# State-space read-out: where the two states of each chunk are summed before the PSUM accumulation

A Trainium2 kernel in raw Bass, reviewed for correctness before it was run.

## The reference

~~~python
import numpy as np
import jax
import jax.numpy as jnp
def _softmax(x, axis=-1):
    return jax.nn.softmax(x, axis=axis)
def _gelu(x):
    return jax.nn.gelu(x, approximate=True)
def _silu(x):
    return jax.nn.silu(x)
def _sigmoid(x):
    return jax.nn.sigmoid(x)
def _layernorm(x, axis=-1, eps=1e-05):
    m = jnp.mean(x, axis=axis, keepdims=True)
    v = jnp.var(x, axis=axis, keepdims=True)
    return (x - m) / jnp.sqrt(v + eps)
def _scatter_add(tgt, idx, src, axis=0):
    return tgt.at[idx].add(src)
def _segment_sum(src, seg, n):
    return jax.ops.segment_sum(src, seg, n)
kernel_name = 'mk_early_fusion_d2_tok_img1024_r4_dbd7f9'
def setup_inputs(seed: int=0):
    np.random.seed(seed)
    _w = jnp.asarray
    def _rec_inputs():
        import jax
        import jax.numpy as jnp
        _rk = jax.random.key(seed)
        x = -0.00016672 + 0.999947 * jax.random.normal(jax.random.fold_in(_rk, 1), (16, 96, 96, 3), jnp.float32)
        txt = -0.000115308 + 1.00019 * jax.random.normal(jax.random.fold_in(_rk, 2), (16, 77, 256), jnp.float32)
        return (x, txt)
    x, txt = _rec_inputs()
    def _L0_tok_setup():
        import jax, jax.numpy as jnp
        import numpy as np
        P = 16
        E = 256
        def patchify(images, patch_size):
            B, H, W, C = images.shape
            hp, wp = (H // patch_size, W // patch_size)
            x = images.reshape(B, hp, patch_size, wp, patch_size, C)
            x = x.transpose(0, 1, 3, 2, 4, 5)
            return x.reshape(B, hp * wp, patch_size * patch_size * C)
        key = jax.random.key(seed)
        k_img, k_w, k_b, k_pos = jax.random.split(key, 4)
        B, H, W, C = (64, 96, 96, 3)
        patch_dim = P * P * C
        patch_count = H // P * (W // P)
        images = jax.random.normal(k_img, (B, H, W, C), dtype=jnp.float32)
        W_proj = jax.random.normal(k_w, (E, patch_dim), dtype=jnp.float32) * patch_dim ** (-0.5)
        b_proj = jax.random.normal(k_b, (E,), dtype=jnp.float32) * 0.02
        pos_emb = jax.random.normal(k_pos, (patch_count, E), dtype=jnp.float32) * 0.02
        return {'images': images, 'W_proj': W_proj, 'b_proj': b_proj, 'pos_emb': pos_emb}
    _L0_tok_all = _L0_tok_setup()
    _L0_tok_in = {k: v for k, v in _L0_tok_all.items() if k in ('W_proj', 'b_proj', 'pos_emb')}
    del _L0_tok_all
    def _L0_attn_setup():
        import jax, jax.numpy as jnp
        import numpy as np
        B, S, D, H = (2, 512, 256, 16)
        HD = D // H
        key = jax.random.key(seed)
        k0, k1, k2 = jax.random.split(key, 3)
        return {'x': jax.random.normal(k0, (B, S, D), jnp.float32), 'qkv_w': jax.random.normal(k1, (D, 3 * D), jnp.float32) / np.sqrt(D).astype(np.float32), 'qkv_b': jnp.zeros((3 * D,), jnp.float32), 'out_w': jax.random.normal(k2, (D, D), jnp.float32) / np.sqrt(D).astype(np.float32), 'out_b': jnp.zeros((D,), jnp.float32)}
    _L0_attn_all = _L0_attn_setup()
    _L0_attn_in = {k: v for k, v in _L0_attn_all.items() if k in ('qkv_w', 'qkv_b', 'out_w', 'out_b')}
    del _L0_attn_all
    def _L0_ffn_setup():
        import jax, jax.numpy as jnp
        import numpy as np
        B, T, C, H, E = (1, 64, 256, 512, 8)
        STD = 0.02
        key = jax.random.key(seed)
        ks = jax.random.split(key, 8)
        f32 = jnp.float32
        return {'x': jax.random.normal(ks[0], (B, T, C), f32), 'up': jax.random.normal(ks[1], (E, H, C), f32) * STD, 'gate': jax.random.normal(ks[2], (E, H, C), f32) * STD, 'down': jax.random.normal(ks[3], (E, C, H), f32) * STD, 'router': jax.random.normal(ks[4], (E, C), f32) * STD, 'w_up_s': jax.random.normal(ks[5], (H, C), f32) * STD, 'w_gate_s': jax.random.normal(ks[6], (H, C), f32) * STD, 'w_down_s': jax.random.normal(ks[7], (C, H), f32) * STD}
    _L0_ffn_all = _L0_ffn_setup()
    _L0_ffn_in = {k: v for k, v in _L0_ffn_all.items() if k in ('up', 'gate', 'down', 'router', 'w_up_s', 'w_gate_s', 'w_down_s')}
    del _L0_ffn_all
    def _L1_attn_setup():
        import jax, jax.numpy as jnp
        import numpy as np
        EMBED = 256
        DSTATE = 16
        DCONV = 4
        DTRANK = 64
        B = 2
        T = 512
        key = jax.random.key(seed)
        ks = jax.random.split(key, 8)
        def w(k, shape, s=0.02):
            return jax.random.normal(k, shape, dtype=jnp.float32) * s
        return dict(x=jax.random.normal(ks[0], (B, T, EMBED), dtype=jnp.float32), in_proj_w=w(ks[1], (2 * EMBED, EMBED)), in_proj_b=jnp.zeros((2 * EMBED,), jnp.float32), conv_w=w(ks[2], (EMBED, 1, DCONV)), conv_b=jnp.zeros((EMBED,), jnp.float32), x_proj_w=w(ks[3], (DTRANK + 2 * DSTATE, EMBED)), x_proj_b=jnp.zeros((DTRANK + 2 * DSTATE,), jnp.float32), dt_proj_w=w(ks[4], (EMBED, DTRANK)), dt_proj_b=jnp.zeros((EMBED,), jnp.float32), A_log=jnp.log(jnp.arange(1, DSTATE + 1, dtype=jnp.float32))[None, :], D_param=jnp.ones((EMBED,), jnp.float32), out_proj_w=w(ks[5], (EMBED, EMBED)), out_proj_b=jnp.zeros((EMBED,), jnp.float32), skip_proj_w=w(ks[6], (EMBED, EMBED)), skip_proj_b=jnp.zeros((EMBED,), jnp.float32))
    _L1_attn_all = _L1_attn_setup()
    _L1_attn_in = {k: v for k, v in _L1_attn_all.items() if k in ('in_proj_w', 'in_proj_b', 'conv_w', 'conv_b', 'x_proj_w', 'x_proj_b', 'dt_proj_w', 'dt_proj_b', 'A_log', 'D_param', 'out_proj_w', 'out_proj_b', 'skip_proj_w', 'skip_proj_b')}
    del _L1_attn_all
    def _L1_ffn_setup():
        import jax, jax.numpy as jnp
        import numpy as np
        QMAX = 127.0
        def _ste_round(v):
            return v + jax.lax.stop_gradient(jnp.round(v) - v)
        def _act_fake_quant(x, clip_factor):
            scale = jax.nn.sigmoid(clip_factor) * jnp.max(jnp.abs(x)) / QMAX
            return jnp.clip(_ste_round(x / scale), -QMAX - 1.0, QMAX) * scale
        def _weight_fake_quant(w):
            scale = jnp.max(jnp.abs(w), axis=1, keepdims=True) / QMAX
            return jnp.clip(_ste_round(w / scale), -QMAX - 1.0, QMAX) * scale
        key = jax.random.key(seed)
        k1, k2, k3, k4 = jax.random.split(key, 4)
        B, S, H, I = (8, 2048, 256, 704)
        return {'x': jax.random.normal(k1, (B, S, H), dtype=jnp.float32), 'clip_x': jnp.full((1,), 4.0, dtype=jnp.float32), 'clip_down': jnp.full((1,), 4.0, dtype=jnp.float32), 'w_gate': jax.random.normal(k2, (I, H), dtype=jnp.float32) * 0.02, 'w_up': jax.random.normal(k3, (I, H), dtype=jnp.float32) * 0.02, 'w_down': jax.random.normal(k4, (H, I), dtype=jnp.float32) * 0.02}
    _L1_ffn_all = _L1_ffn_setup()
    _L1_ffn_in = {k: v for k, v in _L1_ffn_all.items() if k in ('clip_x', 'clip_down', 'w_gate', 'w_up', 'w_down')}
    del _L1_ffn_all
    return {'x': x, 'txt': txt, 'L0_tok_W_proj': _L0_tok_in['W_proj'], 'L0_tok_b_proj': _L0_tok_in['b_proj'], 'L0_tok_pos_emb': _L0_tok_in['pos_emb'], 'L0_attn_qkv_w': _L0_attn_in['qkv_w'], 'L0_attn_qkv_b': _L0_attn_in['qkv_b'], 'L0_attn_out_w': _L0_attn_in['out_w'], 'L0_attn_out_b': _L0_attn_in['out_b'], 'L0_ffn_up': _L0_ffn_in['up'], 'L0_ffn_gate': _L0_ffn_in['gate'], 'L0_ffn_down': _L0_ffn_in['down'], 'L0_ffn_router': _L0_ffn_in['router'], 'L0_ffn_w_up_s': _L0_ffn_in['w_up_s'], 'L0_ffn_w_gate_s': _L0_ffn_in['w_gate_s'], 'L0_ffn_w_down_s': _L0_ffn_in['w_down_s'], 'L1_attn_in_proj_w': _L1_attn_in['in_proj_w'], 'L1_attn_in_proj_b': _L1_attn_in['in_proj_b'], 'L1_attn_conv_w': _L1_attn_in['conv_w'], 'L1_attn_conv_b': _L1_attn_in['conv_b'], 'L1_attn_x_proj_w': _L1_attn_in['x_proj_w'], 'L1_attn_x_proj_b': _L1_attn_in['x_proj_b'], 'L1_attn_dt_proj_w': _L1_attn_in['dt_proj_w'], 'L1_attn_dt_proj_b': _L1_attn_in['dt_proj_b'], 'L1_attn_A_log': _L1_attn_in['A_log'], 'L1_attn_D_param': _L1_attn_in['D_param'], 'L1_attn_out_proj_w': _L1_attn_in['out_proj_w'], 'L1_attn_out_proj_b': _L1_attn_in['out_proj_b'], 'L1_attn_skip_proj_w': _L1_attn_in['skip_proj_w'], 'L1_attn_skip_proj_b': _L1_attn_in['skip_proj_b'], 'L1_ffn_clip_x': _L1_ffn_in['clip_x'], 'L1_ffn_clip_down': _L1_ffn_in['clip_down'], 'L1_ffn_w_gate': _L1_ffn_in['w_gate'], 'L1_ffn_w_up': _L1_ffn_in['w_up'], 'L1_ffn_w_down': _L1_ffn_in['w_down']}
def reference(x, txt, L0_tok_W_proj, L0_tok_b_proj, L0_tok_pos_emb, L0_attn_qkv_w, L0_attn_qkv_b, L0_attn_out_w, L0_attn_out_b, L0_ffn_up, L0_ffn_gate, L0_ffn_down, L0_ffn_router, L0_ffn_w_up_s, L0_ffn_w_gate_s, L0_ffn_w_down_s, L1_attn_in_proj_w, L1_attn_in_proj_b, L1_attn_conv_w, L1_attn_conv_b, L1_attn_x_proj_w, L1_attn_x_proj_b, L1_attn_dt_proj_w, L1_attn_dt_proj_b, L1_attn_A_log, L1_attn_D_param, L1_attn_out_proj_w, L1_attn_out_proj_b, L1_attn_skip_proj_w, L1_attn_skip_proj_b, L1_ffn_clip_x, L1_ffn_clip_down, L1_ffn_w_gate, L1_ffn_w_up, L1_ffn_w_down):
    import jax
    import jax.numpy as jnp
    def _L0_tok_ref(images, W_proj, b_proj, pos_emb):
        import jax, jax.numpy as jnp
        import numpy as np
        P = 16
        E = 256
        def patchify(images, patch_size):
            B, H, W, C = images.shape
            hp, wp = (H // patch_size, W // patch_size)
            x = images.reshape(B, hp, patch_size, wp, patch_size, C)
            x = x.transpose(0, 1, 3, 2, 4, 5)
            return x.reshape(B, hp * wp, patch_size * patch_size * C)
        patches = patchify(images, P)
        out = jnp.einsum('bnd,ed->bne', patches, W_proj) + b_proj + pos_emb[None, :, :]
        return out
    def _L0_attn_ref(x, qkv_w, qkv_b, out_w, out_b):
        import jax, jax.numpy as jnp
        import numpy as np
        B, S, D, H = (2, 512, 256, 16)
        HD = D // H
        b, s, d = x.shape
        h, hd = (H, d // H)
        scale = 1.0 / np.sqrt(hd).astype(np.float32)
        qkv = (x @ qkv_w + qkv_b).reshape(b, s, 3, h, hd)
        q, k, v = (qkv[:, :, 0], qkv[:, :, 1], qkv[:, :, 2])
        logits = jnp.einsum('bqhd,bkhd->bhqk', q, k)
        causal_mask = jnp.triu(jnp.ones((s, s), bool), 1)
        logits = jnp.where(causal_mask, -jnp.inf, logits) * scale
        att = jax.nn.softmax(logits, axis=-1)
        out = jnp.einsum('bhqk,bkhd->bqhd', att, v).reshape(b, s, d)
        return out @ out_w + out_b
    def _L0_ffn_ref(x, up, gate, down, router, w_up_s, w_gate_s, w_down_s):
        import jax, jax.numpy as jnp
        import numpy as np
        B, T, C, H, E = (1, 64, 256, 512, 8)
        STD = 0.02
        b, t, c = x.shape
        x_ = x.reshape(b * t, c)
        logits = x_ @ router.T
        idx = jnp.argmax(logits, axis=-1)
        onehot = jax.nn.one_hot(idx, router.shape[0], dtype=x.dtype)
        u = jnp.einsum('bc,ehc->ebh', x_, up)
        g = jnp.einsum('bc,ehc->ebh', x_, gate)
        h = jax.nn.silu(g) * u
        ye = jnp.einsum('ebh,ech->ebc', h, down)
        y = jnp.einsum('ebc,be->bc', ye, onehot)
        ys = jax.nn.silu(x_ @ w_gate_s.T) * (x_ @ w_up_s.T) @ w_down_s.T
        return (y + ys).reshape(b, t, c)
    def _L1_attn_ref(x, in_proj_w, in_proj_b, conv_w, conv_b, x_proj_w, x_proj_b, dt_proj_w, dt_proj_b, A_log, D_param, out_proj_w, out_proj_b, skip_proj_w, skip_proj_b):
        import jax, jax.numpy as jnp
        import numpy as np
        EMBED = 256
        DSTATE = 16
        DCONV = 4
        DTRANK = 64
        B = 2
        T = 512
        Bsz, Tlen, Dm = x.shape
        xr = x @ in_proj_w.T + in_proj_b
        x_in, res = jnp.split(xr, 2, axis=-1)
        xc = jax.lax.conv_general_dilated(x_in.transpose(0, 2, 1), conv_w, (1,), [(DCONV - 1, 0)], dimension_numbers=('NCH', 'OIH', 'NCH'), feature_group_count=Dm)
        xc = (xc + conv_b[None, :, None]).transpose(0, 2, 1)
        xc = jax.nn.silu(xc)
        ssm = xc @ x_proj_w.T + x_proj_b
        delta, Bp, Cp = jnp.split(ssm, [DTRANK, DTRANK + DSTATE], axis=-1)
        delta = jax.nn.softplus(delta @ dt_proj_w.T + dt_proj_b)
        A = -jnp.exp(A_log)
        dA = jnp.exp(delta[..., None] * A)
        dBu = delta[..., None] * Bp[:, :, None, :] * xc[..., None]
        def op(l, r):
            Ai, Bi = l
            Aj, Bj = r
            return (Aj * Ai, Bj + Aj * Bi)
        _, ys = jax.lax.associative_scan(op, (dA, dBu), axis=1)
        y = (ys * Cp[:, :, None, :]).sum(-1)
        y = y + xc * D_param
        y = y * jax.nn.silu(res)
        return y @ out_proj_w.T + out_proj_b + (x @ skip_proj_w.T + skip_proj_b)
    def _L1_ffn_ref(x, clip_x, clip_down, w_gate, w_up, w_down):
        import jax, jax.numpy as jnp
        import numpy as np
        QMAX = 127.0
        def _ste_round(v):
            return v + jax.lax.stop_gradient(jnp.round(v) - v)
        def _act_fake_quant(x, clip_factor):
            scale = jax.nn.sigmoid(clip_factor) * jnp.max(jnp.abs(x)) / QMAX
            return jnp.clip(_ste_round(x / scale), -QMAX - 1.0, QMAX) * scale
        def _weight_fake_quant(w):
            scale = jnp.max(jnp.abs(w), axis=1, keepdims=True) / QMAX
            return jnp.clip(_ste_round(w / scale), -QMAX - 1.0, QMAX) * scale
        xq = _act_fake_quant(x, clip_x[0])
        gate = jnp.einsum('bsh,ih->bsi', xq, _weight_fake_quant(w_gate))
        up = jnp.einsum('bsh,ih->bsi', xq, _weight_fake_quant(w_up))
        h = _act_fake_quant(jax.nn.silu(gate) * up, clip_down[0])
        return jnp.einsum('bsi,hi->bsh', h, _weight_fake_quant(w_down))
    h = _L0_tok_ref(x, L0_tok_W_proj, L0_tok_b_proj, L0_tok_pos_emb)
    h = jnp.concatenate([h, txt], axis=1)
    h = h + _L0_attn_ref(_layernorm(h, axis=-1), L0_attn_qkv_w, L0_attn_qkv_b, L0_attn_out_w, L0_attn_out_b)
    h = h + _L0_ffn_ref(_layernorm(h, axis=-1), L0_ffn_up, L0_ffn_gate, L0_ffn_down, L0_ffn_router, L0_ffn_w_up_s, L0_ffn_w_gate_s, L0_ffn_w_down_s)
    h = h + _L1_attn_ref(_layernorm(h, axis=-1), L1_attn_in_proj_w, L1_attn_in_proj_b, L1_attn_conv_w, L1_attn_conv_b, L1_attn_x_proj_w, L1_attn_x_proj_b, L1_attn_dt_proj_w, L1_attn_dt_proj_b, L1_attn_A_log, L1_attn_D_param, L1_attn_out_proj_w, L1_attn_out_proj_b, L1_attn_skip_proj_w, L1_attn_skip_proj_b)
    h = h + _L1_ffn_ref(_layernorm(h, axis=-1), L1_ffn_clip_x, L1_ffn_clip_down, L1_ffn_w_gate, L1_ffn_w_up, L1_ffn_w_down)
    return h
_drawn_inputs = setup_inputs
def setup_inputs(seed=0):
    import zlib
    import numpy as np
    out = dict(_drawn_inputs(seed))
    spreads = {'L0_attn_qkv_b': (0.0, 0.1),
     'L0_attn_out_b': (0.0, 0.1),
     'L1_attn_in_proj_b': (0.0, 0.8),
     'L1_attn_conv_b': (0.0, 0.8),
     'L1_attn_x_proj_b': (0.0, 0.8),
     'L1_attn_dt_proj_b': (0.0, 0.8),
     'L1_attn_D_param': (1.0, 0.6),
     'L1_attn_out_proj_b': (0.0, 0.8),
     'L1_attn_skip_proj_b': (0.0, 0.8)}
    factors = {'L0_tok_b_proj': 2.856,
     'L0_tok_pos_emb': 4.069,
     'L1_attn_in_proj_w': 8.0,
     'L1_attn_conv_w': 8.0,
     'L1_attn_x_proj_w': 8.0,
     'L1_attn_dt_proj_w': 8.0,
     'L1_attn_A_log': 8.0,
     'L1_attn_out_proj_w': 8.0,
     'L1_attn_skip_proj_w': 8.0,
     'L1_ffn_w_gate': 8.0,
     'L1_ffn_w_up': 8.0,
     'L1_ffn_w_down': 8.0}
    for name, (base, spread) in spreads.items():
        noise = np.random.default_rng([zlib.crc32(name.encode()), seed]).standard_normal(out[name].shape)
        drawn = base * np.exp(spread * noise) if base else spread * noise
        out[name] = jnp.asarray(drawn.astype(out[name].dtype))
    for name, factor in factors.items():
        out[name] = (out[name] * factor).astype(out[name].dtype)
    return out
~~~

## The kernel before

This version passed the check below.

Parts that the change does not touch are left out, as marked.

~~~python
from contextlib import ExitStack
import numpy as np
import concourse.bass as bass
from concourse import mybir
F32 = mybir.dt.float32
BF16 = mybir.dt.bfloat16
I32 = mybir.dt.int32
ALU = mybir.AluOpType
ACT = mybir.ActivationFunctionType
AX = mybir.AxisListType
P = 128
B, IMG, TXT, D = 16, 36, 77, 256
S = IMG + TXT
SROWS = S // 16 * 16
ATTN_LOADS = 10
T = B * S
KT = D // P
PATCH = 768
PK = PATCH // P
HEADS, HD = 16, 16
QUADS = HEADS // 4
HT8 = P // HD
EXPERTS, HID = 8, 512
HT = HID // P
EPS = 1e-5
LN_OPS, LN_VAR = 11, 7
CHOICE_OPS = 6
WORK = 9472
NEG = -1e30
UP, GATE, DOWN, EW = 0, KT * HID, 2 * KT * HID, 2 * KT * HID + HT * D
STATES, TAPS, RANK = 16, 4, 64
GB = 2
GROUPS = B // GB
N = GB * S
CHUNKS = STATES // 2
FFN, FT, FP = 704, 8, 88
QMAX = 127.0
ROUND = 1.5 * 2.0 ** 23
S4 = S + S % 2
PAIRED = (6, 7)
AT_CONV, AT_SILU, AT_RANK, AT_RANK_OUT, AT_DT, AT_SOFTPLUS, AT_STEPS = 0, 2, 2, 3, 3, 4, 5
AT_GATE, AT_OUT, AT_RESID = 0, 1, 2
AT_NORMALISE, AT_TURN, AT_IN, AT_PAD = 4, 5, 6, 7
OPENING = 1
AT_SKIP = 4
FIRST_SEQS, OTHER_SEQS = slice(0, 2 * GB), slice(2 * GB, B)
BUT_ONE_SEQS, ONE_SEQ = slice(0, B - 1), slice(B - 1, B)
ROUTER_BANKS = (0, 1, 3, 4)
TAIL_SEQS = 4
EARLY_SEQS, LAST_SEQS = slice(0, B - GB), slice(B - GB, B)
FG = 4
ETILE = 128
ETILES = (T + EXPERTS * (ETILE - 1)) // ETILE
SLOTS = ETILES * ETILE
C_ID, C_MQ, C_MK, C_UP = 0, 128, 128 + S, 128 + 2 * S
C_REP = C_UP + S
C_E8 = C_REP + 32
C_K128 = C_E8 + EXPERTS
NK128 = (T + ETILE - 1) // ETILE
C_TILE = C_K128 + NK128
C_RES = C_TILE + ETILES
C_RES8 = C_RES + EXPERTS * B
NCONST = C_RES8 + EXPERTS
class Seq:
    def __init__(self, eng, sem, base=0):
        self.eng, self.sem, self.base, self.n = eng, sem, base, 0
    def done(self, instruction):
        instruction.then_inc(self.sem, 1)
        self.n += 1
    def wait(self):
# ... lines 71 to 74 left out
def build(nc, a, out):
    ctx = ExitStack()
    with ctx:
        def sb(name, shape, dt=F32):
            return ctx.enter_context(nc.sbuf_tensor(name, shape, dt))
        def sem(name):
            return ctx.enter_context(nc.semaphore(name))
        ps = ctx.enter_context(nc.psum_tensor("ps", [P, 8, 512], F32))
# ... lines 83 to 96 left out
        work = sb("work", [P, WORK])
        ident = const[:, C_ID:C_ID + P]
        def psb(bank):
            return ps[:, bank, :].bitcast(BF16)
        def decay_ps(n):
            return ps[:, 4 + n, 0:KT * N].rearrange("p (q s) -> p q s", s=S)
        def view(store, at, shape, parts=P):
            n = int(np.prod(shape))
            v = store[0:parts, at:at + n]
            if len(shape) > 1:
                names = "abcd"[:len(shape)]
                v = v.rearrange(f"p ({' '.join(names)}) -> p {' '.join(names)}", **{k: s for k, s in zip(names[1:], shape[1:])})
            return v
# ... lines 110 to 184 left out
        slots_in = nc.dram_tensor("slots_in", (SLOTS, D), F32).ap()
        slots_out = nc.dram_tensor("slots_out", (SLOTS, D), F32).ap()
# ... lines 187 to 202 left out
        c_rows = [nc.dram_tensor(f"c_rows{n}", (STATES, N), F32).ap() for n in range(2)]
# ... lines 204 to 288 left out
        y_ps, yT_ready, ssm_ps, resid3_ready = sem("y_ps"), sem("yT_ready"), sem("ssm_ps"), sem("resid3_ready")
        pair_ready, decay_zero = sem("pair_ready"), sem("decay_zero")
        patch_in = [sem(f"patch_in{n}") for n in range(PK // 2)]
        clip_in, ffn_d_in = sem("clip_in"), sem("ffn_d_in")
# ... lines 293 to 306 left out
        def _(sp):
# ... lines 308 to 354 left out
            for j in (ETILES - 2, ETILES - 1):
                store_tile(j, j % 2)
            for g in range(GROUPS):
                par = g % 2
                sp.wait_ge(proj_ready, 4 * g + 2)
                sp.dma_start(c_rows[par], bc[STATES:2 * STATES, :]).then_inc(c_out, 16)
                sp.wait_ge(c_out, 16 * (g + 1))
                if g >= 2:
                    sp.wait_ge(read_ready, CHUNKS * (g - 1) + 2)
                sp.dma_start(c_all[par], c_rows[par].unsqueeze(0).broadcast_to([P, STATES, N])).then_inc(c_in[par], 16)
            for n in range(B // 2):
# ... lines 366 to 369 left out
        def pool_attention(pool):
# ... lines 371 to 375 left out
            def add_bias(b):
                pool.wait_ge(xn_ready, b + 1)
                pool.wait_ge(qz_ready, 2 * b + 2)
                pool.tensor_tensor(resid[:, b, :], resid[:, b, :], o_b, ALU.add).then_inc(bias_added, 1)
                pool.wait_ge(bias_added, b + 1)
            pool.wait_ge(attn_in, ATTN_LOADS * 16)
# ... lines 382 to 385 left out
        def pool_ffn(pool):
            pool.sem_inc(hid_odd, 2)
            with pool.Fori(0, FG) as g:
                for m in range(1, FT, 2):
                    pool.wait_ge(fgate_ready, g * FT + m + 1)
                    pool.wait_ge(fup_ready, g * (FT // 2) + m // 2 + 3)
                    pool.tensor_tensor(hid[:, m, bass.ds(g * 4 * S, 4 * S)], f_up[m // 2 % 2], f_gate[m % 4], ALU.mult).then_inc(hid_odd, 1)
            for b in range(B):
                pool.wait_ge(fy_ready, b + 1)
                pool.tensor_tensor(resid[:, b, :], resid[:, b, :], answer_f[b % 2], ALU.add).then_inc(final_ready, 1)
        def pool_ssm(pool):
            def split(g, par):
                pool.wait_ge(proj_ready, 4 * g + 4)
                mid, low = slice(32, 64), slice(64, 96)
                pool.tensor_tensor(bc_rest[low, :], bc[low, :], bc_hi[low, :], ALU.subtract).then_inc(bc_step, 1)
                pool.tensor_tensor(bc_mid[low, :], bc[low, :], bc_hi[low, :], ALU.subtract).then_inc(bc_step, 1)
                pool.tensor_tensor(bc3[par][mid, :], bc[mid, :], bc_hi[mid, :], ALU.subtract).then_inc(bc3_ready, 1)
                pool.wait_ge(bc_step, 2 * g + 2)
                pool.tensor_tensor(bc3[par][low, :], bc_rest[low, :], bc_mid[low, :], ALU.subtract).then_inc(bc3_ready, 1)
            def step(g, par, c_loads, more=True):
                for c in range(CHUNKS):
                    k = g * CHUNKS + c
                    kp = c % 2
                    if more and c == 5:
                        pool.wait_ge(read_ready, k + 2)
                        split(g + 1, 1 - par)
                        pool.wait_ge(bc3_ready, 2 * g + 4)
                    if c == 0:
                        pool.wait_ge(c_in[par], c_loads)
                    pool.wait_ge(state_ready, 2 * k + 4)
                    pool.wait_ge(read_used, k + 1)
                    pool.tensor_tensor(read[kp], state[kp], c_all[par][:, 2 * c:2 * c + 2, :].unsqueeze(2).broadcast_to([P, 2, KT, N]), ALU.mult)\
                        .then_inc(read_ready, 1)
            pool.wait_ge(pads_zero, 1)
            for done in gathered:
                pool.wait_ge(done, 64)
            split(0, 0)
            pool.wait_ge(bc3_ready, 2)
            step(0, 0, 16)
            with pool.Fori(0, (GROUPS - 2) // 2) as i:
                for half in range(2):
                    step(2 * i + 1 + half, 1 - half, 16 * i + 16 + 16 * half)
            step(GROUPS - 1, 1, 16 * (GROUPS // 2), more=False)
        @block.gpsimd
        def _(pool):
            pool.memset(zero, 0.0).then_inc(zero_set, 1)
            pool.memset(onesf[:, :], 1.0).then_inc(pool_set, 1)
            pool.memset(round_at[:, 0:1], ROUND).then_inc(pool_set, 1)
            pool.memset(round_at[:, 1:2], -ROUND).then_inc(pool_set, 1)
            pool.memset(ones2[:, :], 1.0).then_inc(pool_set, 1)
            pool.memset(negmax, 0.0).then_inc(pool_set, 1)
            pool.memset(vh, 1.0).then_inc(pool_set, 1)
            pool_attention(pool)
            pool.wait_ge(slots_zeroed, 16)
            pool.wait_ge(slots_ready, 1)
            pool.wait_ge(xn2_ready, B)
            for b in range(B):
                pool.indirect_dma_start(slots_in, bass.IndirectOffsetOnAxis(ap=slot[:, b:b + 1], axis=0), xn2[:, b, :], None).then_inc(scattered, 16)
            pool.wait_ge(scattered, 16 * B)
            pool.wait_ge(wqT_ps, 2 * FT)
            pool.wait_ge(ey_ps, ETILES)
            pool.memset(xpad, 0.0).then_inc(pads_zero, 1)
            for par in range(2):
                pool.wait_ge(ey_out[par], 16 * (ETILES // 2))
# ... lines 450 to 496 left out
        def act_tokens(act):
            for pair in range(B // 2):
                act.wait_ge(tokback_ps, pair + 1)
                act.activation(resid[0:IMG, 2 * pair:2 * pair + 2, :],
                               ps[0:IMG, 4 + pair % 4, :].rearrange("p (b d) -> p b d", b=2), ACT.Copy).then_inc(img_ready, 1)
        def act_router(act):
            for b in range(B):
# ... lines 504 to 553 left out
        def act_ffn(act):
# ... lines 555 to 573 left out
            with act.Fori(0, FG // 2) as turn:
                for m2 in range(2 * FT):
# ... lines 576 to 578 left out
                    act.wait_ge(fgate_ps, g * FT + m + 1)
                    act.wait_ge((hid_even, hid_odd)[m % 2], before)
                    act.activation(f_gate[pair], ps[0:FP, 2 * pair, 0:4 * S], ACT.Silu, scale=gscale[:, m:m + 1]).then_inc(fgate_ready, 1)
                    if m % 2 == 1:
                        act.wait_ge(fup_ps, g * FT + m + 1)
                        act.activation(f_up[m // 2 % 2], ps[0:FP, 2 * pair + 1, 0:4 * S], ACT.Copy, scale=uscale[:, m:m + 1]).then_inc(fup_ready, 1)
            act.wait_ge(fscale_ready, 3)
            def round_hid(piece):
# ... lines 587 to 596 left out
        def act_ssm(act):
# ... lines 598 to 634 left out
            def decays(g, c, par, first=False):
# ... lines 636 to 638 left out
                for n in range(2):
                    if not first:
                        act.wait_ge(state_ready, 2 * k + n + 1)
                    act.activation(decay_ps(n)[:, :, 1:], delta[par].rearrange("p k (b s) -> p (k b) s", b=GB)[:, :, 1:],
                                   ACT.Exp, scale=a_neg[:, 2 * c + n:2 * c + n + 1]).then_inc(decay_ready, 1)
            def step(g, par, more=True, before=True, turn_next=True):
                for c in range(CHUNKS):
                    if c < CHUNKS - 1:
# ... lines 647 to 716 left out
        def dve_tokens(dve):
            dve.wait_ge(const_in, 16)
            dve.tensor_copy(identb[:, :], ident).then_inc(cast_done, 1)
            for m, c in ((mask_q, C_MQ), (mask_k, C_MK)):
                dve.tensor_copy(m[:, :], const[0:S, c:c + S]).then_inc(cast_done, 1)
# ... lines 722 to 724 left out
            for m in range(KT):
                dve.tensor_scalar(pos[:, m, :], pos[:, m, :], tok_bias[:, m:m + 1], None, ALU.add).then_inc(cast_done, 1)
            dve.wait_ge(cast_done, 5 + KT)
            for m in range(KT):
                for c in range(2):
                    dve.wait_ge(tok_ps, 2 * m + c + 1)
                    h = B // 2 * IMG
                    dve.tensor_tensor(tokT[:, m, c * h:(c + 1) * h].rearrange("p (b n) -> p b n", n=IMG),
                                      ps[:, 2 * m + c, 0:h].rearrange("p (b n) -> p b n", n=IMG),
                                      pos[:, m, :].unsqueeze(1).broadcast_to([P, B // 2, IMG]), ALU.add).then_inc(tokT_ready, 1)
            dve.wait_ge(txt_in, 16)
            for b in range(B):
# ... lines 737 to 739 left out
        def dve_attention(dve):
# ... lines 741 to 747 left out
            def values(b):
                dve.wait_ge(v_ps, b + 1)
                dve.tensor_tensor(vh[:, :, 0:HD], ps[0:S, 0, 0:D].rearrange("p (h e) -> p h e", h=HEADS),
                                  v_b.rearrange("p (h e) -> p h e", h=HEADS), ALU.add).then_inc(v_ready, 1)
            def maxima(b):
                for r in range(QUADS):
# ... lines 754 to 771 left out
            def add_resid(b):
                dve.wait_ge(oproj_ps, b + 1)
                dve.wait_ge(bias_added, b + 1)
                dve.tensor_tensor(resid[:, b, :], ps[0:S, 2, 0:D], resid[:, b, :], ALU.add).then_inc(resid1_ready, 1)
                dve.wait_ge(resid1_ready, b + 1)
                dve.bn_stats(stats[:, b, :], resid[:, b, :]).then_inc(stats_done, 1)
# ... lines 778 to 850 left out
        def dve_shared(dve):
            def group(g):
# ... lines 853 to 857 left out
                for pair in range(2):
                    dve.wait_ge(sdown_ps, 2 * g + pair + 1)
                    r = resid[:, bass.ds(4 * g + 2 * pair, 2), :]
                    dve.tensor_tensor(r, ps[0:S, pair, :].rearrange("p (b d) -> p b d", b=2), r, ALU.add).then_inc(sresid_ready, 1)
            group(0)
            dve_slots(dve)
# ... lines 864 to 929 left out
        def dve_ffn(dve):
# ... lines 931 to 967 left out
            def products_and_maxima(g, last=False):
                for m in range(0, FT, 2):
                    if m + 4 < FT:
                        product(g, m + 4)
                    elif not last:
                        product(g + 1, m + 4 - FT)
                    greatest(g, m)
# ... lines 975 to 984 left out
            for k in range(KT):
                dve.tensor_scalar(diag_d[:, k, :], ident, dcol[:, k:k + 1], None, ALU.mult).then_inc(dscale_ready, 1)
            dve.wait_ge(dscaleT_ps, 1)
            q.step(dve.tensor_copy(dscale, ps[:, 6, 0:D]))
# ... lines 989 to 1005 left out
        def dve_ssm_tables(dve):
# ... lines 1007 to 1009 left out
            for m in range(KT):
                for t in range(TAPS):
                    dve.tensor_scalar(conv_diag[:, m, t, :], ident, conv_w[:, m, t:t + 1], None, ALU.mult).then_inc(diag_done, 1)
                dve.tensor_scalar(d_diag[:, m, :], ident, d_par[:, m:m + 1], None, ALU.mult).then_inc(diag_done, 1)
            dve.tensor_copy(pick, const[0:96, C_REP:C_REP + 32].unsqueeze(2).broadcast_to([96, 32, P])).then_inc(pick_done, 1)
        def dve_ssm(dve):
            def add_answers(seqs):
                for b in range(seqs.start, seqs.stop):
                    dve.wait_ge(gathered[b // 4], 64)
                    dve.tensor_tensor(resid[:, b, :], resid[:, b, :], xn2[:, b, :], ALU.add).then_inc(resid2_ready, 1)
                    dve.wait_ge(resid2_ready, b + 1)
                    dve.bn_stats(stats[:, b, :], resid[:, b, :]).then_inc(stats_done, 1)
                dve.wait_ge(stats_done, 2 * B + seqs.stop)
            dve_weights_down(dve)
            add_answers(FIRST_SEQS)
            dve_layernorm(dve, 3, FIRST_SEQS)
            for counted in (state_ready, read_ready, read_used, drive_ready):
                dve.sem_inc(counted, 2)
            dve.sem_inc(yT_ready, 1)
            def normalise(g):
                for r in range(GB):
                    b = GB * g + r
                    dve.tensor_scalar(xn3[r], resid[:, b, :], mean[:, bass.ds(b, 1)], rstd[:, bass.ds(b, 1)],
                                      ALU.subtract, ALU.mult).then_inc(xn3_ready, 1)
            def steps(g, par):
                dve.wait_ge(softplus_ready, g + 1)
                dve.wait_ge(xc_ready, KT * g + KT)
                dve.tensor_tensor(delta[par], sp_relu, sp_abs, ALU.add).then_inc(delta_ready, 1)
                dve.wait_ge(delta_ready, g + 1)
                dve.tensor_tensor(dx[par], delta[par], xc[par], ALU.mult).then_inc(dx_ready, 1)
            def chunk(g, c, par):
                k, kp = g * CHUNKS + c, c % 2
                dve.wait_ge(b_ps, k + 1)
                if c == 0:
                    dve.wait_ge(dx_ready, g + 1)
                dve.tensor_tensor(drive[kp], dx[par].unsqueeze(1).broadcast_to([P, 2, KT, N]),
                                  ps[:, 2 + kp, 0:2 * N].rearrange("p (n s) -> p n s", n=2).unsqueeze(2).broadcast_to([P, 2, KT, N]),
                                  ALU.mult).then_inc(drive_ready, 1)
                dve.wait_ge(drive_ready, k + 3)
                dve.wait_ge(read_ready, k + 1)
                for n in range(2):
                    dve.wait_ge(decay_ready, 2 * k + n + 1)
                    dve.tensor_tensor_scan(state[kp][:, n].rearrange("p k s -> p (k s)"), decay_ps(n).rearrange("p q s -> p (q s)"),
                                           drive[kp][:, n].rearrange("p k s -> p (k s)"), 0.0, ALU.mult, ALU.add).then_inc(state_ready, 1)
            def pair(g, c):
                if c in PAIRED:
                    dve.wait_ge(read_ready, g * CHUNKS + c + 3)
                    r = read[c % 2]
                    dve.tensor_tensor(r[:, 0], r[:, 0], r[:, 1], ALU.add).then_inc(pair_ready, 1)
            def gate(g, par):
                dve.wait_ge(y_ps, g + 1)
                dve.wait_ge(res_ready, KT * g + KT)
                dve.tensor_tensor(yT, ps[:, 6, 0:KT * N].rearrange("p (k s) -> p k s", k=KT), silu_res[par], ALU.mult).then_inc(yT_ready, 1)
            def add_resid(g):
                dve.wait_ge(ssm_ps, g + 1)
                r = resid[:, bass.ds(GB * g, GB), :]
                dve.tensor_tensor(r, ps[0:S, 7, :].rearrange("p (b d) -> p b d", b=GB), r, ALU.add).then_inc(resid3_ready, 1)
                dve.wait_ge(resid3_ready, g + 1)
                for q in range(GB):
                    dve.bn_stats(stats[:, GB * g + q, :], resid[:, GB * g + q, :]).then_inc(stats_done, 1)
            def step(g, par, more=True, before=True, turn_next=True):
                for c in range(CHUNKS):
                    if turn_next and c == AT_NORMALISE:
                        normalise(g + 2)
                    chunk(g, c, par)
                    if c > 0:
                        pair(g, c - 1)
                    elif before:
                        pair(g - 1, CHUNKS - 1)
                    if before and c == AT_GATE:
                        gate(g - 1, 1 - par)
                    if before and c == AT_RESID:
                        add_resid(g - 1)
                    if more and c == AT_STEPS:
                        steps(g + 1, 1 - par)
                    if not more:
                        if c == 3:
                            dve.wait_ge(stats_done, 3 * B + EARLY_SEQS.stop)
                            dve_layernorm(dve, 5, EARLY_SEQS)
                        if c >= 4:
                            for b in range(4 * (c - 4), min(4 * (c - 4) + 4, EARLY_SEQS.stop)):
                                dve_xn4(dve, b)
            dve.wait_ge(ey_ps, ETILES)
            normalise(0)
            add_answers(OTHER_SEQS)
            dve.wait_ge(x3T_ps, 1)
            normalise(1)
            dve_layernorm(dve, 4, OTHER_SEQS)
            dve.wait_ge(wqT_ready, 2 + 2 * FT + 4)
            for n in range(2):
                dve.memset(decay_ps(n)[:, :, 0:1], 0.0).then_inc(decay_zero, 1)
            dve.wait_ge(decay_zero, 2)
            steps(0, 0)
            step(0, 0, before=False)
            with dve.Fori(0, (GROUPS - 4) // 2) as i:
                for half in range(2):
                    step(2 * i + 1 + half, 1 - half)
            step(GROUPS - 3, 1)
            step(GROUPS - 2, 0, turn_next=False)
            step(GROUPS - 1, 1, more=False, turn_next=False)
            pair(GROUPS - 1, CHUNKS - 1)
            gate(GROUPS - 1, 1)
            add_resid(GROUPS - 1)
        @block.vector
        def _(dve):
            dve_tokens(dve)
            dve_layernorm(dve, 0)
            dve_attention(dve)
            dve_clips(dve)
            dve_router(dve)
            dve_shared(dve)
            dve_experts(dve)
            dve_ssm(dve)
            dve_ffn(dve)
        def pe_tokens(pe):
            h = B // 2 * IMG
            for part in range(PK // 2):
                pe.wait_ge(patch_in[part], 32)
                for m in range(KT):
                    for c in range(2):
                        for k in range(2 * part, 2 * part + 2):
                            last = pe.matmul(ps[:, 2 * m + c, 0:h], tok_w[:, k, m * P:(m + 1) * P], patches[:, k, c * h:(c + 1) * h],
                                             start=k == 0, stop=k == PK - 1)
                        if part == PK // 2 - 1:
                            last.then_inc(tok_ps, 1)
            pe.wait_ge(tokT_ready, 4)
            pe.wait_ge(const_in, 16)
            for pair in range(B // 2):
                bank = 4 + pair % 4
                if pair >= 4:
                    pe.wait_ge(img_ready, pair - 3)
                for r in range(2):
                    for m in range(KT):
                        b = 2 * pair + r
                        last = pe.transpose(ps[0:IMG, bank, r * D + m * P:r * D + (m + 1) * P], tokT[:, m, b * IMG:(b + 1) * IMG], ident)
                last.then_inc(tokback_ps, 1)
        def pe_attention(pe):
            def turn_x(b, after_v=True):
# ... lines 1148 to 1150 left out
                for k in range(KT):
                    last = pe.transpose(ps[:, 0, k * S:(k + 1) * S], xn[:, k * P:(k + 1) * P], ident[0:S, 0:S])
                last.then_inc(xnT_ps, 1)
            def queries_keys(b):
                pe.wait_ge(xT_ready, b + 1)
                for t in range(2 * KT):
                    for k in range(KT):
                        last = pe.matmul(ps[:, 1, t * S:(t + 1) * S], qk_w[:, k, t, :], xT[:, k, :],
                                         start=k == 0, stop=k == KT - 1, skip_group_check=True)
                last.then_inc(qk_ps, 1)
            def values(b):
                for k in range(KT):
                    last = pe.matmul(ps[0:S, 0, 0:D], xT[:, k, :], v_w[:, k, :], start=k == 0, stop=k == KT - 1, skip_group_check=True)
                last.then_inc(v_ps, 1)
            def scores(b, r):
                pe.wait_ge(qk_ready, 4 * b + r // 2 * 2 + 2)
                pe.wait_ge(kz_ready, 2 * b + r // 2 + 1)
                pe.matmul(ps[0:S, 3 + r, 0:4 * S], qkT[:, r // 2, :], kz[:, 4 * r:4 * r + 4, :], start=True, stop=False, skip_group_check=True)
                mask(r, mask_q, stop=True).then_inc(score_ps, 1)
            def scores_t(b, r):
                pe.wait_ge(qz_ready, 2 * b + r // 2 + 1)
                pe.wait_ge(negmax_ready, 4 * b + r + 1)
                pe.matmul(ps[0:S, 3 + r, 0:4 * S], qkT[:, KT + r // 2, :], qz[:, 4 * r:4 * r + 4, :], start=True, stop=False, skip_group_check=True)
                mask(r, mask_k, stop=False)
            def mask(r, m, stop):
                return pe.matmul(ps[0:S, 3 + r, 0:4 * S], identb[0:S, 0:S], m[:, :].unsqueeze(1).broadcast_to([S, 4, S]),
                                 start=False, stop=stop, skip_group_check=True)
            def turn_max(b):
                pe.wait_ge(negmax3_ready, b + 1)
                pe.transpose(ps[0:96, 7, 0:S], negmax.rearrange("p n h -> p (n h)"), ident[0:S, 0:S]).then_inc(nmT_ps, 1)
            def less_max(b):
                pe.wait_ge(nm_hi_ready, 2 * b + 2)
                pe.wait_ge(nm3_ready, 2 * b + 2)
                for r in range(QUADS):
                    for j in range(4):
                        last = pe.matmul(ps[0:S, 3 + r, j * S:(j + 1) * S], max_pick[:, 4 * r + j, 0:S], nm3, start=False, stop=True, skip_group_check=True)
                    last.then_inc(scoreT_ps, 1)
            def weighted(b):
                pe.wait_ge(v_ready, b + 1)
                for r in range(QUADS):
                    pe.wait_ge(probs_ready, QUADS * b + r + 1)
                    for j in range(4):
                        c = slice(32 * j, 32 * j + 32)
                        last = pe.matmul(ps[c, 7, r * S:(r + 1) * S], vh[:, 4 * r + j, :], probs[:, r, j, :],
                                         start=True, stop=True, tile_position=(0, 32 * j), skip_group_check=True)
                last.then_inc(av_ps, 1)
            def spread_sums(b, first=False):
# ... lines 1198 to 1274 left out
        def pe_shared(pe):
            pe.wait_ge(xT2_ready, B)
            def group(g):
# ... lines 1278 to 1286 left out
                for pair in range(2):
                    pe.wait_ge(sresid_ready, 2 * g + pair + 1)
                    for r in range(2):
                        for m in range(HT):
# ... lines 1291 to 1359 left out
        def pe_weights_down(pe):
            pe.wait_ge(wq_ready, 2 * FT + 1)
            pe.wait_ge(eh_ready, ETILES)
            for n in range(4):
                for m in range(2 * n, 2 * n + 2):
                    for k in range(KT):
                        at = m % 2 * D + k * P
                        last = pe.transpose(ps[0:FP, 1 + n, at:at + P], raw_d[:, k, m * FP:(m + 1) * FP], ident)
                last.then_inc(wqT_ps, 1)
        def pe_ffn(pe):
            def scales(turn, parts):
                pe.wait_ge(amax_ready, turn + 1)
                pe.transpose(ps[0:1, 7, 0:parts], amax[0:parts, :], ident[0:parts, 0:parts]).then_inc(amaxT_ps, 1)
                pe.wait_ge(scale_ready, turn + 1)
                pe.matmul(ps[:, 7, 0:2], ones, amax1[:, 1:3], start=True, stop=True).then_inc(scale_ps, 1)
# ... lines 1375 to 1384 left out
            with pe.Fori(0, FG) as g:
                for m in range(FT):
                    pair = m % 4
                    pe.wait_ge((hid_even, fup_ready)[m % 2], g * (FT // 2) + m // 2 + 1)
                    for bank, w, done in ((2 * pair, gq, fgate_ps), (2 * pair + 1, uq, fup_ps)):
                        for k in range(KT):
                            last = pe.matmul(ps[0:FP, bank, 0:4 * S], w[:, k, m * FP:(m + 1) * FP], xqT[:, k, bass.ds(g * 4 * S, 4 * S)],
# ... lines 1392 to 1395 left out
            for k in range(KT):
                last = pe.matmul(ps[:, 6, k * P:(k + 1) * P], onesf[:, :], diag_d[:, k, :], start=True, stop=True, skip_group_check=True)
            last.then_inc(dscaleT_ps, 1)
            for b in range(B):
# ... lines 1400 to 1405 left out
        def pe_ssm(pe):
            def turn(g, first=False):
# ... lines 1408 to 1410 left out
                for k in range(KT):
                    for r in range(GB):
                        last = pe.transpose(ps[:, 0, k * N + r * S:k * N + (r + 1) * S], xn3[r][:, k * P:(k + 1) * P], ident[0:S, 0:S])
                last.then_inc(x3T_ps, 1)
            def project_in(g, par, half, first=False):
# ... lines 1416 to 1418 left out
                for m in range(half * KT, half * KT + KT):
                    for k in range(KT):
                        last = pe.matmul(ps[:, 1 - m // KT, m % KT * N:(m % KT + 1) * N], in_w[:, k, m * P:(m + 1) * P], x3T[par][:, k, :],
                                         start=k == 0, stop=k == KT - 1, skip_group_check=True)
                    if m % KT == KT - 1:
                        last.then_inc((xin_ps, res_ps)[m // KT], 1)
            def convolve(g):
                pe.wait_ge(xpad_ready, KT * g + KT)
                for m in range(KT):
                    for t in range(TAPS):
                        last = pe.matmul(ps[:, 1, m * N:(m + 1) * N], conv_diag[:, m, t, :], xpad[:, m, :, t:t + S],
                                         start=t == 0, stop=t == TAPS - 1, skip_group_check=True)
                last.then_inc(conv_ps, 1)
            def project_x(g, par):
                pe.wait_ge(xc_ready, KT * g + KT)
                pe.wait_ge(res_ready, KT * g + KT)
                for w, rows, at in ((rank_w, RANK, 0), (bc_w, 96, N)):
                    for k in range(KT):
                        last = pe.matmul(ps[0:rows, 0, at:at + N], w[:, k, :], xc[par][:, k, :], start=k == 0, stop=k == KT - 1,
                                         skip_group_check=True)
                last.then_inc(proj_ps, 1)
            def project_dt(g):
                pe.wait_ge(proj_ready, 4 * g + 1)
                for m in range(KT):
                    last = pe.matmul(ps[:, 1, m * N:(m + 1) * N], dt_w[:, m * P:(m + 1) * P], rankT, start=True, stop=True, skip_group_check=True)
                last.then_inc(dt_ps, 1)
            def spread(g, c, par):
                k, kp = g * CHUNKS + c, c % 2
                if c == 0:
                    pe.wait_ge(bc3_ready, 2 * g + 2)
                    pe.wait_ge(proj_ready, 4 * g + 4)
                pe.wait_ge(drive_ready, k + 1)
                for n in range(2):
                    last = pe.matmul(ps[:, 2 + kp, n * N:(n + 1) * N], pick[:, 2 * c + n, :], bc3[par], start=True, stop=True, skip_group_check=True)
                last.then_inc(b_ps, 1)
            def reduce(g, c, par):
                k, kp = g * CHUNKS + c, c % 2
                if c == 0:
                    pe.wait_ge(yT_ready, g + 1)
                pe.wait_ge(read_ready, k + 3)
                if c in PAIRED:
                    pe.wait_ge(pair_ready, len(PAIRED) * g + PAIRED.index(c) + 1)
                for n in range(1 if c in PAIRED else 2):
                    last = pe.matmul(ps[:, 6, 0:KT * N], ident, read[kp][:, n].rearrange("p k s -> p (k s)"), start=c == 0 and n == 0,
                                     stop=False, skip_group_check=True)
                last.then_inc(read_used, 1)
                if c == CHUNKS - 1:
                    for m in range(KT):
                        last = pe.matmul(ps[:, 6, m * N:(m + 1) * N], d_diag[:, m, :], xc[par][:, m, :], start=False, stop=True,
                                         skip_group_check=True)
                    last.then_inc(y_ps, 1)
            def skip(g, par):
                for r in range(GB):
                    for k in range(KT):
                        pe.matmul(ps[0:S, 7, r * D:(r + 1) * D], x3T[par][:, k, r * S:(r + 1) * S], skip_w[:, k, :], start=r == 0 and k == 0,
                                  stop=False, skip_group_check=True)
                    pe.matmul(ps[0:S, 7, r * D:(r + 1) * D], ones2[:, 0:S], outskip_b, start=False, stop=False, skip_group_check=True)
            def project_out(g):
                pe.wait_ge(yT_ready, g + 2)
                for r in range(GB):
                    for k in range(KT):
                        last = pe.matmul(ps[0:S, 7, r * D:(r + 1) * D], yT[:, k, r * S:(r + 1) * S], out_w[:, k, :], start=False,
                                         stop=k == KT - 1, skip_group_check=True)
                last.then_inc(ssm_ps, 1)
            def step(g, par, more=True, before=True, turn_next=True):
                for c in range(CHUNKS):
                    if c < CHUNKS - 1:
                        spread(g, c + 1, par)
                    elif more:
                        spread(g + 1, 0, 1 - par)
                    if not before and c <= OPENING:
                        project_in(1, 1, c)
                    if c == 0 and before:
                        reduce(g - 1, CHUNKS - 1, 1 - par)
                    if more:
                        if c == (AT_CONV if before else OPENING):
                            convolve(g + 1)
                        if c == AT_DT:
# ... lines 1497 to 1502 left out
                    if c > 0:
                        reduce(g, c - 1, par)
                    if before and c == AT_OUT:
                        project_out(g - 1)
                    if more and c == AT_RANK:
                        project_x(g + 1, 1 - par)
                    if c == AT_SKIP:
                        if before:
                            pe.wait_ge(resid3_ready, g)
                        skip(g, par)
# ... lines 1513 to 1522 left out
            spread(0, 0, 0)
            step(0, 0, before=False)
            with pe.Fori(0, (GROUPS - 4) // 2) as i:
                for half in range(2):
                    step(2 * i + 1 + half, 1 - half)
            step(GROUPS - 3, 1)
            step(GROUPS - 2, 0, turn_next=False)
            step(GROUPS - 1, 1, more=False, turn_next=False)
            reduce(GROUPS - 1, CHUNKS - 1, 1)
            project_out(GROUPS - 1)
        @block.tensor
        def _(pe):
# ... lines 1535 to 1542 left out
def _constants():
# ... lines 1544 to 1549 left out
    c[:, C_REP:C_REP + 32] = np.tile(np.eye(32), (4, 1))
# ... lines 1551 to 1558 left out
def _layout(x, n):
# ... lines 1560 to 1587 left out
    a["bc_w"] = _tiles(np.tile(m["x_proj_w"][RANK:], (3, 1)).T)
    a["bc_b"] = np.tile(m["x_proj_b"][RANK:], 3)[:, None]
# ... lines 1590 to 1599 left out
def kernel(**inputs):
# ... lines 1601 to 1605 left out
    a = {k: nc.dram_tensor("in_" + k, v.shape, mybir.dt.from_np(v.dtype), kind="ExternalInput").ap() for k, v in arrays.items()}
    out = nc.dram_tensor("out", (B, S, D), F32, kind="ExternalOutput").ap()
# ... lines 1608 to 1611 left out
~~~

## The change

Each chunk of the scan yields products for two states, and the identity matmuls on TensorE accumulate them into bank 6. The change has GpSimd add the two halves of `read[kp]` in place right after it makes the product, for every chunk instead of only chunks 6 and 7. VectorE then loses its pairing work, and TensorE issues one fp32 identity matmul per chunk, gated by `pair_ready`. `PAIRED` and its special cases disappear.

~~~diff
--- before.py
+++ after.py
@@ -36,9 +36,8 @@
 FFN, FT, FP = 704, 8, 88
 QMAX = 127.0
 ROUND = 1.5 * 2.0 ** 23
 S4 = S + S % 2
-PAIRED = (6, 7)
 AT_CONV, AT_SILU, AT_RANK, AT_RANK_OUT, AT_DT, AT_SOFTPLUS, AT_STEPS = 0, 2, 2, 3, 3, 4, 5
 AT_GATE, AT_OUT, AT_RESID = 0, 1, 2
 AT_NORMALISE, AT_TURN, AT_IN, AT_PAD = 4, 5, 6, 7
 OPENING = 1
@@ -415,8 +414,10 @@
                     pool.wait_ge(state_ready, 2 * k + 4)
                     pool.wait_ge(read_used, k + 1)
                     pool.tensor_tensor(read[kp], state[kp], c_all[par][:, 2 * c:2 * c + 2, :].unsqueeze(2).broadcast_to([P, 2, KT, N]), ALU.mult)\
                         .then_inc(read_ready, 1)
+                    pool.wait_ge(read_ready, k + 3)
+                    pool.tensor_tensor(read[kp][:, 0], read[kp][:, 0], read[kp][:, 1], ALU.add).then_inc(pair_ready, 1)
             pool.wait_ge(pads_zero, 1)
             for done in gathered:
                 pool.wait_ge(done, 64)
             split(0, 0)
@@ -1050,13 +1051,8 @@
                 for n in range(2):
                     dve.wait_ge(decay_ready, 2 * k + n + 1)
                     dve.tensor_tensor_scan(state[kp][:, n].rearrange("p k s -> p (k s)"), decay_ps(n).rearrange("p q s -> p (q s)"),
                                            drive[kp][:, n].rearrange("p k s -> p (k s)"), 0.0, ALU.mult, ALU.add).then_inc(state_ready, 1)
-            def pair(g, c):
-                if c in PAIRED:
-                    dve.wait_ge(read_ready, g * CHUNKS + c + 3)
-                    r = read[c % 2]
-                    dve.tensor_tensor(r[:, 0], r[:, 0], r[:, 1], ALU.add).then_inc(pair_ready, 1)
             def gate(g, par):
                 dve.wait_ge(y_ps, g + 1)
                 dve.wait_ge(res_ready, KT * g + KT)
                 dve.tensor_tensor(yT, ps[:, 6, 0:KT * N].rearrange("p (k s) -> p k s", k=KT), silu_res[par], ALU.mult).then_inc(yT_ready, 1)
@@ -1071,12 +1067,8 @@
                 for c in range(CHUNKS):
                     if turn_next and c == AT_NORMALISE:
                         normalise(g + 2)
                     chunk(g, c, par)
-                    if c > 0:
-                        pair(g, c - 1)
-                    elif before:
-                        pair(g - 1, CHUNKS - 1)
                     if before and c == AT_GATE:
                         gate(g - 1, 1 - par)
                     if before and c == AT_RESID:
                         add_resid(g - 1)
@@ -1106,9 +1098,8 @@
                     step(2 * i + 1 + half, 1 - half)
             step(GROUPS - 3, 1)
             step(GROUPS - 2, 0, turn_next=False)
             step(GROUPS - 1, 1, more=False, turn_next=False)
-            pair(GROUPS - 1, CHUNKS - 1)
             gate(GROUPS - 1, 1)
             add_resid(GROUPS - 1)
         @block.vector
         def _(dve):
@@ -1454,15 +1445,11 @@
             def reduce(g, c, par):
                 k, kp = g * CHUNKS + c, c % 2
                 if c == 0:
                     pe.wait_ge(yT_ready, g + 1)
-                pe.wait_ge(read_ready, k + 3)
-                if c in PAIRED:
-                    pe.wait_ge(pair_ready, len(PAIRED) * g + PAIRED.index(c) + 1)
-                for n in range(1 if c in PAIRED else 2):
-                    last = pe.matmul(ps[:, 6, 0:KT * N], ident, read[kp][:, n].rearrange("p k s -> p (k s)"), start=c == 0 and n == 0,
-                                     stop=False, skip_group_check=True)
-                last.then_inc(read_used, 1)
+                pe.wait_ge(pair_ready, k + 1)
+                pe.matmul(ps[:, 6, 0:KT * N], ident, read[kp][:, 0].rearrange("p k s -> p (k s)"), start=c == 0,
+                          stop=False, skip_group_check=True).then_inc(read_used, 1)
                 if c == CHUNKS - 1:
                     for m in range(KT):
                         last = pe.matmul(ps[:, 6, m * N:(m + 1) * N], d_diag[:, m, :], xc[par][:, m, :], start=False, stop=True,
                                          skip_group_check=True)
~~~

## The check

The check is the build for the chip, then a run in the instruction-level simulator with its race detector on. The run must end, and the outputs must be finite and agree with the reference within bounds. The ways it can end:

A. it passes
B. a data race: two accesses to the same memory (SBUF, PSUM or DRAM) that nothing orders, a PSUM bank conflict among them
C. a semaphore race: a wait that different increments can meet, or an increment or clear that is not ordered with a wait and can change what the wait sees
D. deadlock or hang: instructions wait on each other for ever, whether the build finds the cycle, the simulator stops, or the run times out
E. NaN or inf turns up in an output or on the way
F. wrong values: finite, but they differ from the reference by more than the check allows
G. a read of memory that was never written or still holds another tile's data, or an access out of bounds
H. the build refuses the kernel: no space, an operand or instruction that the hardware rules do not allow, or a check of the builder such as low-precision accumulation
I. the chip stops the program with an error

## The review, before the run

Sizes: `GROUPS` = 8 and `CHUNKS` = 8, so k runs from 0 to 63. N = 226 and `KT*N` = 452 columns, which fits one PSUM bank.

**Product then sum on GpSimd.** The sum reads what the preceding GpSimd instruction wrote, and issue order alone is not enough there. The code adds `pool.wait_ge(read_ready, k + 3)`. VectorE seeds `read_ready` with 2 and each product adds 1, so after product k it is exactly k+3. No other increment can satisfy the wait early. The seed precedes product 0, because that product waits `state_ready` >= 4, which needs VectorE scans issued after the seed. The in-place sum has identical input and output patterns, `read[kp][:, 0]`, so elements do not cross.

**`pair_ready`.** It is unseeded. GpSimd now increments it once per chunk, and the VectorE increments are removed. TensorE waits `pair_ready >= k + 1`, which is exactly sum k. Inside the `Fori` bodies g is `2 * i + 1 + half` on both engines. Trips are 1 + 4 + 1 for groups 0 to 5 on TensorE, then 6 and 7. On GpSimd they are group 0, six looped groups and the last. Both reach 64.

**Reuse of `read[kp]`.** Product k waits `read_used >= k + 1`. With a seed of 2, that means reduce k-2 is complete. Reduce k-2 had itself waited for sum k-2. So neither the sum's read of half 1 nor TensorE's read of half 0 can overlap the rewrite. `read_used` still rises once per chunk, now on the only matmul.

**`state` and `c_all`.** VectorE's `read_ready, k + 1` and SP's `CHUNKS * (g - 1) + 2` both count products. The sum increments a different semaphore, so these counts are unchanged. The sum touches neither buffer.

**VectorE waits that disappeared.** `pair(g, 6)` waited for `read_ready` 8g+9, and the next chunk's scan waits for the same value. `pair(g, 7)` waited for 8g+10, and `gate(g)` follows at once. It waits `y_ps`, which comes after reduce (g, 7) and hence after sum and product (g, 7). The rewrite of `drive` does not need the old wait. The previous chunk's `decay_ready` wait goes through ScalarE's `state_ready` wait, which covers scans k-2. The one slightly weaker stretch is `dve_xn4` for b = 12 and 13 in the last group's c = 7. It no longer follows product 62. That matters only if `dve_xn4` touches memory that overlays a buffer of product 62 (`state[0]`, `read[0]` or `c_all[1]`), whose allocations are not shown, and nothing suggests it does.

**Deadlock.** Sum k directly follows product k on GpSimd and needs nothing but that product. Reduce k therefore waits for nothing new on another engine. The `c == 5` split still waits for projections that TensorE issues by c = 3; the reduces ahead of those need sums of chunks already produced. `gate(g - 1)` needs reduce (g-1, 7), which needs neither that gate nor a later chunk on GpSimd.

**Split overlap.** Before the split, `read_ready, k + 2` ensures product k-1 is done, but sum k-1 may still be running. The split touches `bc`, `bc_hi`, `bc_rest`, `bc_mid` and `bc3`. These cannot share `read`, which TensorE still has to read.

**PSUM.** `start=c == 0` opens bank 6 once per group and later chunks accumulate. The Trainium skill's PSUM page says the opening matmul clears the written bits for the bank, so one start per group is right. The `yT_ready` wait keeps that start after the previous gate's read. `d_diag` still closes the group.

**Legality.** All operands of the new GpSimd instruction are fp32 SBUF with shape [128, 2, 226]. The skill's GPSIMD page forbids PSUM operands, which are not used.

**Numerics.** One fp32 add replaces one fp32 PSUM accumulation. The rounding change is tiny, and a flipped quantisation step downstream is a small isolated error. The router's argmax comes earlier and is untouched.

**Names.** No visible use of `PAIRED` or the VectorE `pair` helper remains.

Least trust: orderings in the omitted lines that might have leaned on VectorE's removed `read_ready` waits, chiefly around `dve_xn4` in the last group.

A 90%, B 4%, C 1%, D 2%, E 0.5%, F 1%, G 0.5%, H 1%, I 0%.

Forecast: A

## The result

The version failed with a data race.

~~~text
RaceCondition: Serialization hazard (Pool instruction with Q7 core 4 reading SBUF partitions 64-79 then Pool instruction with Q7 core 0 reading SBUF partitions 64-79): the earlier instruction is Pool instruction #122 and engine Pool is only synchronized with Pool instructions through #121 when the current instruction issues; two Q7 cores both reading, or both writing, the same 16 SBUF partitions at the same time can corrupt data and hang the Pool engine (seen on trn2 hardware). Make the Pool engine wait for the earlier instruction's completion before it issues the current one.
Earlier instruction:
I-409 :  PL TensorTensor wait:S[read_ready]>=7 out=[dt.float32@arena_set+18378:[[24576, 128], [1, 452]]] in=[dt.float32@arena_set+18378:[[24576, 128], [1, 452]], dt.float32@arena_set+18830:[[24576, 128], [1, 452]]] op=AluOpType.add  update:S[pair_ready]++1
Current instruction:
I-412 :  PL TensorTensor wait:S[proj_ready]>=8 out=[dt.float32@arena_set+1577004:[[24576, 32], [1, 226]]] in=[dt.float32@arena_set+1576778:[[24576, 32], [1, 226]], dt.bfloat16@arena_set+3154460:[[49152, 32], [1, 226]]] op=AluOpType.subtract  update:S[bc_step]++1
~~~

## The repair

A later version passed the same check. Against the failing version:

~~~diff
--- before.py
+++ after.py
@@ -400,19 +400,19 @@
                 pool.tensor_tensor(bc_mid[low, :], bc[low, :], bc_hi[low, :], ALU.subtract).then_inc(bc_step, 1)
                 pool.tensor_tensor(bc3[par][mid, :], bc[mid, :], bc_hi[mid, :], ALU.subtract).then_inc(bc3_ready, 1)
                 pool.wait_ge(bc_step, 2 * g + 2)
                 pool.tensor_tensor(bc3[par][low, :], bc_rest[low, :], bc_mid[low, :], ALU.subtract).then_inc(bc3_ready, 1)
             def step(g, par, c_loads, more=True):
                 for c in range(CHUNKS):
                     k = g * CHUNKS + c
                     kp = c % 2
                     if more and c == 5:
-                        pool.wait_ge(read_ready, k + 2)
+                        pool.wait_ge(pair_ready, k)
                         split(g + 1, 1 - par)
                         pool.wait_ge(bc3_ready, 2 * g + 4)
                     if c == 0:
                         pool.wait_ge(c_in[par], c_loads)
                     pool.wait_ge(state_ready, 2 * k + 4)
                     pool.wait_ge(read_used, k + 1)
                     pool.tensor_tensor(read[kp], state[kp], c_all[par][:, 2 * c:2 * c + 2, :].unsqueeze(2).broadcast_to([P, 2, KT, N]), ALU.mult)\
                         .then_inc(read_ready, 1)
                     pool.wait_ge(read_ready, k + 3)
~~~

## Why

The fault lies between two GpSimd instructions, the in-place sum that the change added and the first subtraction of `split`.

The sum's line is `pool.tensor_tensor(read[kp][:, 0], read[kp][:, 0], read[kp][:, 1], ALU.add).then_inc(pair_ready, 1)`. I-409 waits for `read_ready` >= 7. The sum waits for `k + 3`, so k = 4, which is group 0, c = 4. Its operands start at elements 18378 and 18830 of an arena with 24576 elements per partition, so at partition 0, and cover 128 partitions.

The next trip has c = 5, k = 5, and `more` is true. It runs `pool.wait_ge(read_ready, k + 2)` and then `split(1, 1)`. I-412 waits for `proj_ready` >= 8, which is `4 * g + 4` with g = 1, and increments `bc_step`. It is therefore the first subtraction of that split. Its input at 1576778 lies past 64 * 24576 = 1572864, so it starts at partition 64 and covers 32 partitions, which is `low`.

The wait in front of the split asks for 5 + 2 = 7. Sum 4 had already waited for 4 + 3 = 7. The second wait is met at once and orders nothing new: it proves that product 4 has finished and says nothing about sum 4. That matches "only synchronized with Pool instructions through #121", with the sum as #122. The `proj_ready` wait does not close the gap either, because TensorE issues that projection at `c == AT_RANK`, which is 2, without needing sum 4.

By the tool's account, core 4 can thus still be reading partitions 64-79 for the sum while core 0 reads the same partitions for the subtraction. The addresses do not overlap. The rule broken is that two Q7 cores must not both read, or both write, the same 16 partitions at the same time.

Before the change, the last GpSimd instruction ahead of this split was product 4. `read_ready` >= 7 is the seed of 2 plus five products, so that wait emptied GpSimd of earlier work. The change put a newer instruction behind the counted one, signalled on another semaphore, and left the wait as it was.

The repair is one line, `pool.wait_ge(pair_ready, k)`. `pair_ready` has no seed and rises once per sum, so at k = 5 the value 5 means that sums 0 to 4 are complete. Each sum waits for its own product, so the products are complete too. The same arithmetic holds at c = 5 of every later group that splits. This cures the fault: it waits for the completion that was missing. It cannot deadlock, since sum k-1 is already issued on the same engine and needs only product k-1. The diff has no other line, and the repaired version passed.

The run does not settle whether any value would have come out wrong, since the program stopped at the hazard. The assignment of core 0 to partitions 64-79 rests on the tool's message. The Trainium skill's GPSIMD Engine Reference says that core 0 can reach those partitions, but also that `tensor_tensor` works on each core's native sixteen.

## On a chip

By the tool message, it may fail there too: two Q7 cores reading the same 16 partitions together "can corrupt data and hang the Pool engine (seen on trn2 hardware)". The skill's GPSIMD Engine Reference supports the timing half, since a core starts its next Pool instruction while other cores may still be busy with the previous one. No run on a chip is shown for this kernel.

## The review in hindsight

The review found the exact overlap and closed it on the wrong ground: "`read_ready, k + 2` ensures product k-1 is done, but sum k-1 may still be running. The split touches `bc`, `bc_hi`, `bc_rest`, `bc_mid` and `bc3`. These cannot share `read`". It assumed that two GpSimd instructions conflict only when their addresses do.

The read-against-read rule is not spelled out in the skill's GPSIMD page, which describes stale reads between cores and gives `tensor_tensor` native partitions. The code still carried a clue. By the printed names, the split touches none of the data that `read_ready` guards, and the product after it reads nothing that `pool.wait_ge(bc3_ready, 2 * g + 4)` guards. Two waits on GpSimd's own earlier work, with no data passed between the products and the split to explain them, bracket the move between 128-partition and 32-partition instructions. Asking why they stand there would have suggested that they are meant to drain the engine.

Counting would then have shown the drain to be lost: `k + 2` at k = 5 equals the `k + 3` that the sum had just waited for at k = 4, so the front bracket had become empty. The review gave B 4% and placed its least trust on `dve_xn4`.

## What to carry to other kernels

When an instruction is added after one that a later wait counts, check whether that wait was meant to drain the engine, and if so make it cover the new last instruction as well as everything it covered before. A wait that guards no visible data may be such a drain, so find its purpose before calling it enough. On GpSimd, look at moves between instructions with different start partitions: the checker rejects two Q7 cores reading the same 16 partitions with no completion wait or explicit drain between them, even at disjoint addresses. A wait whose value the same engine has already waited for orders nothing new, as long as the semaphore has not been cleared or lowered in between.
